# A change to a kernel

A Trainium2 kernel in raw Bass. Each change is traced through the code before it is run; then its result is given, and at the end why.

## The inputs

From the reference program:

~~~python
kernel_name = 'mk_prb_d1_jaxref_r4_40b166'
_drawn_inputs = setup_inputs
def setup_inputs(seed: int=0):
    np.random.seed(seed)
    _w = jnp.asarray
    def _L0_attn_setup():
        import jax, jax.numpy as jnp
        import numpy as np
        import math
        FACTOR = 1
        key = jax.random.key(seed)
        x = jax.random.normal(key, (8, 128, 1024), dtype=jnp.float32)
        return {'x': x}
    _L0_attn_in = _L0_attn_setup()
    def _L0_ffn_setup():
        import jax, jax.numpy as jnp
        import numpy as np
        _TRIPLES = [(1, 2, 3), (1, 4, 5), (1, 7, 6), (2, 4, 6), (2, 5, 7), (3, 4, 7), (3, 6, 5)]
        def _oct_struct():
            S = np.zeros((8, 8, 8), np.float32)
            S[0, 0, 0] = 1.0
            for i in range(1, 8):
                S[0, i, i] = 1.0
                S[i, 0, i] = 1.0
                S[i, i, 0] = -1.0
            for a, b, c in _TRIPLES:
                for x, y, z in ((a, b, c), (b, c, a), (c, a, b)):
                    S[x, y, z] = 1.0
                    S[y, x, z] = -1.0
            return jnp.asarray(S)
        S_OCT = _oct_struct()
        N_EMBD = 1024
        HIDDEN = 2732
        def ternary_dequant(W):
            scale = jnp.mean(jnp.abs(W))
            Wq = scale * jnp.clip(jnp.round(W / scale), -1.0, 1.0)
            return W + jax.lax.stop_gradient(Wq - W)
        def oct_ternary_linear(xp, W):
            Wq = ternary_dequant(W)
            M = jnp.einsum('jik,jod->koid', S_OCT, Wq)
            return jnp.einsum('...id,koid->...ko', xp, M)
        key = jax.random.key(seed)
        k1, k2, k3, k4 = jax.random.split(key, 4)
        B, T = (2, 512)
        d8, h8 = (N_EMBD // 8, HIDDEN // 8)
        std_in = 1.0 / np.sqrt(N_EMBD)
        std_h = 1.0 / np.sqrt(HIDDEN)
        return {'x': jax.random.normal(k1, (B, T, N_EMBD), jnp.float32), 'w_gate': jax.random.normal(k2, (8, h8, d8), jnp.float32) * std_in, 'w_up': jax.random.normal(k3, (8, h8, d8), jnp.float32) * std_in, 'w_down': jax.random.normal(k4, (8, d8, h8), jnp.float32) * std_h}
    _L0_ffn_in = _L0_ffn_setup()
    _d = {'L0_attn_x': _L0_attn_in['x'], 'L0_ffn_w_gate': _L0_ffn_in['w_gate'], 'L0_ffn_w_up': _L0_ffn_in['w_up'], 'L0_ffn_w_down': _L0_ffn_in['w_down']}
    _x0 = _d['L0_attn_x']
    _d['L0_attn_x'] = jax.random.normal(jax.random.fold_in(jax.random.key(seed), 1), (1, 2048, 1024), dtype=_x0.dtype)
    del _x0
    return _d
def setup_inputs(seed=0):
    import zlib
    import numpy as np
    out = dict(_drawn_inputs(seed))
    spreads = {}
    factors = {}
    for name, (base, spread) in spreads.items():
        noise = np.random.default_rng([zlib.crc32(name.encode()), seed]).standard_normal(out[name].shape)
        drawn = base * np.exp(spread * noise) if base else spread * noise
        out[name] = jnp.asarray(drawn.astype(out[name].dtype))
    for name, factor in factors.items():
        out[name] = (out[name] * factor).astype(out[name].dtype)
    return out
~~~

## The kernel

This version passes the check below. Parts that the changes do not touch are left out, as marked.

~~~python
def octonion_ffn_attention_kernel(nc, x, w_gate, w_up, w_down, dft, lag, out):
    import concourse.bass as bass
    from concourse import mybir
    from contextlib import ExitStack
    F32, F16, I32 = mybir.dt.float32, mybir.dt.float16, mybir.dt.int32
    ALU, ACT, AX = mybir.AluOpType, mybir.ActivationFunctionType, mybir.AxisListType
    P = 128
    ROWS, D = x.shape
    NJ, HB, DB = w_gate.shape
    NC = 3
    CH = -(-HB // NC)
    WIDE = tuple(len(range(c, HB, NC)) for c in range(NC))
    T = 256
    NT = T // P
    G = ROWS // T
    NTILE = ROWS // P
    N_W = NJ * HB * DB
    EPS = 1e-5
    XS = 512.0
    HS = 2.0 ** -7
    POWER = 1.0 / 4096.0
    MARGIN = 112.0
    LAG_SCALE = 16.0
    NL = lag.shape[2]
    NQ = dft.shape[1]
    TOP = 6
    STEPS = 35
    FEW = 64
    UP_SPECTRAL = (((0, 0, 10), (0, 11, 12), (1, 1, 13), (1, 10, 11), (2, 4, 8), (2, 15, 14), (3, 5, 15), (3, 14, 9)),
                   ((0, 6, 12), (0, 7, 8), (1, 12, 13), (1, 13, 9), (2, 2, 14), (2, 3, 10), (3, 8, 15), (3, 9, 11)))
    UP_TERMS = (((0, 18, 1), (0, 19, 5), (1, 20, 3), (1, 23, 6), (2, 16, 2), (2, 21, 4), (3, 17, 7), (3, 22, 0)),
                ((0, 19, 1), (0, 20, 6), (1, 18, 4), (1, 23, 2), (2, 21, 0), (2, 22, 5), (3, 16, 7), (3, 17, 3)))
    DOWN_SPECTRAL = (((0, 2, 9), (0, 9, 13), (1, 3, 12), (1, 8, 8), (2, 6, 11), (2, 13, 15), (3, 7, 14), (3, 12, 10)),
                     ((0, 0, 15), (0, 11, 8), (1, 1, 9), (1, 10, 14), (2, 4, 13), (2, 15, 10), (3, 5, 11), (3, 14, 12)))
    DOWN_TERMS = (((0, 20, 2), (0, 23, 7), (1, 16, 1), (1, 17, 5), (2, 18, 3), (2, 21, 4), (3, 19, 6), (3, 22, 0)),
                  ((0, 21, 2), (0, 24, 4), (1, 19, 0), (1, 20, 7), (2, 22, 5), (2, 23, 1), (3, 18, 6), (3, 25, 3)))
    UP_EIGHTS = ((16, 0, 1, 1), (17, 1, 3, -1), (20, 4, 2, 1), (22, 6, 2, -1))
    DOWN_EIGHTS = ((16, 0, 4, 1), (20, 4, 2, -1), (22, 6, 2, 1), (24, 0, 2, -1))
    NS, NSD = 24, 26
    DIRECTS = 2
    product = {(0, i): (i, 1) for i in range(NJ)}
    product.update({(i, 0): (i, 1) for i in range(NJ)})
    product.update({(i, i): (0, -1) for i in range(1, NJ)})
    for a, b, c in ((1, 2, 3), (1, 4, 5), (1, 7, 6), (2, 4, 6), (2, 5, 7), (3, 4, 7), (3, 6, 5)):
        for i, j, k in ((a, b, c), (b, c, a), (c, a, b)):
            product[i, j], product[j, i] = (k, 1), (k, -1)
    DIRECT = [[(k // 2, j, 4 * (i % 2) + i // 2, -sign if k == 6 else sign) for (j, i), (k, sign) in product.items() if k % 2 == Y] for Y in range(2)]
    neg_no = {(0, 0): 0, (1, 0): 1, (0, 1): 2, (1, 1): 3}
    opening = ((("T", 0, 0), 0), (("X", 0, 0), 1), (("X", 0, 1), 2), (("G", 0, 0, 0), 3), (("G", 0, 0, 1), 0), (("T", 1, 0), 1), (("T", 0, 2), 2),
               (("T", 1, 2), 1), (("U", 0, 0, 0), 3), (("F", 0), 0), (("T", 0, 1), 1), (("U", 0, 0, 1), 2), (("T", 1, 1), 1),
               (("X", 1, 0), 3), (("G", 0, 1, 0), 0), (("T", 2, 0), 1), (("X", 1, 1), 2), (("G", 0, 1, 1), 3), (("T", 2, 1), 1),
               (("U", 0, 1, 0), 0), (("T", 2, 2), 1), (("U", 0, 1, 1), 2))
    OPEN = len(opening)
    units = [u for u, _ in opening]
    units += [("G", 0, 2, 0), ("U", 0, 2, 0), ("G", 0, 2, 1), ("U", 0, 2, 1), ("F", 1)]
    for g in range(1, G):
        for c in range(NC):
            units += [("G", g, c, 0)]
            if c == 1 or c == 2 and g < G - 1:
                units += [("N", g - 1, c - 1)]
            units += [("U", g, c, 0)]
            if c and g < G - 1:
                units += [("X", g + 1, c - 1)]
            units += [("G", g, c, 1), ("U", g, c, 1)]
            if c == 2 and g < G - 1:
                units += [("F", g + 1)]
    units += [("N", G - 2, 1)] + [("-", i) for i in range(4)] + [("N", G - 1, 0), ("N", G - 1, 1), ("-", 4), ("R",)]
    N = len(units)
    inner = {u: ("x", "gate", "up", "f", "next")[i] for g in range(1, G - 1)
             for i, u in enumerate((("X", g + 1, 1), ("G", g, 2, 1), ("U", g, 2, 1), ("F", g + 1), ("G", g + 1, 0, 0)))}
    inner.update({("U", g, 2, 0): "first" for g in range(1, G - 1)})
    inner.update({u: "ahead" for u in [("U", G - 1, 2, 0)]})
    place = {u: n for n, u in enumerate(units)}
    bank = [b for _, b in opening] + [(n - OPEN + 3) % 4 for n in range(OPEN, N)]
    owner = {u: ([units[i] for i in range(n - 1, -1, -1) if bank[i] == bank[n] and units[i][0] != "-"] + [None])[0] for n, u in enumerate(units)}
    def is_direct(u):
        return u[0] in "GU" and u[1] == 0 and u[2] < DIRECTS
    def rank(kinds, direct=(False, True)):
        return {u: i for i, u in enumerate(u for u in units if u[0] in kinds and is_direct(u) in direct)}
    prod_no = rank("GUN")
    sums_no = rank("GUN", (False,))
    quad_no = rank("GUNX", (False,))
    x_no, f_no, t_no = rank("X"), rank("F"), rank("T")
    slots_no = {("T", *t): i for i, t in enumerate(((0, 2), (1, 0), (1, 2), (0, 1), (1, 1), (2, 0), (2, 1), (2, 2)))}
    eights_no = {("T", *t): i for i, t in enumerate(((0, 2), (1, 2), (2, 0), (2, 1), (2, 2), (0, 0), (1, 0), (0, 1), (1, 1)))}
    g_no, u_no, n_no = rank("G"), rank("U"), rank("N")
    LAST = len(u_no) - 1
    halves, free_after = {}, {(G - 1, NC - 1): [("U", G - 2, NC - 1, 1)]}
    spare = [(i, None) for i in range(8)]
    for u in units:
        if u[0] == "U" and u[3] == 0 and u[1:3] != (G - 1, NC - 1):
            two = sorted(spare[:2])
            spare = spare[2:]
            halves[u[1:3]] = tuple(i for i, _ in two)
            free_after[u[1:3]] = [n for _, n in two if n]
        if u[0] == "N":
            spare += [(halves[u[1], c][u[2]], u) for c in range(NC) if (u[1], c) in halves]
    sum_at, var_at, rstd_at, norm_at, dot_at, dot_sum_at, power_at, refine_at = {}, {}, {}, {}, {}, {}, {}, {}
    for g in range(2, G):
        a, b = g - 2, g - 1
        if g == 2:
            power_at[u_no["U", 0, 1, 0]] = g
        else:
            sum_at[place["G", b, 0, 0]] = g
            var_at[place["U", b, 0, 0]], var_at[place["G", b, 0, 1]] = (g, 0), (g, 1)
            power_at[u_no["U", b - 1, 2, 1]] = g
        refine_at[place["G", b, 1, 0]] = g
        norm_at[place["N", b - 1, 0]] = g
        dot_at[u_no["U", b, 1, 1]] = g
        dot_sum_at[place["N", b - 1, 1] + 1] = g
    rstd_at[0] = 1
    silu_at, product_at = {}, {}
    lags_at = {place[u] + 2: u for u in f_no if u[1] == 1}
    x_sums = {place[u] + 1: u for u in x_no if u[1] > 1}
    for u in g_no:
        if place[u] >= OPEN:
            silu_at[place[u] + (3 if u == ("G", 0, 2, 0) else 2)] = u
    for u in u_no:
        if place[u] >= OPEN:
            product_at[place[u] + 2] = u
    high_at = {OPEN + 1: ("U", 0, 1, 1)}
    round_at = {OPEN + 1: ("U", 0, 1, 0), OPEN + 4: ("U", 0, 1, 1)}
    z_at = {}
    for u in u_no:
        _, g, c, Y = u
        if place[u] >= OPEN:
            late = 6 if g == 0 or c == 2 else 4 if (c, Y, g) == (1, 0, G - 1) else 5
            if (g, c) == (G - 1, NC - 1):
                late = 4 + 3 * (1 - Y)
            high_at[place[u] + 3] = u
            round_at[place[u] + late] = u
    for _, g, t in n_no:
        z_at[place["N", g, t] + (t if g == G - 1 else 1 if t == 0 else 2 if g == G - 2 else 3)] = (g, t)
    bound_at = place["N", G - 1, 1]
    ctx = ExitStack()
    with ctx:
        def sb(name, shape, dt):
            return ctx.enter_context(nc.sbuf_tensor(name, shape, dt))
        def sem(name):
            return ctx.enter_context(nc.semaphore(name))
        wg = sb("wg", [P, NC, NS, P], F16)
        wu = sb("wu", [P, NC, NS, P], F16)
        wd = sb("wd", [P, NSD, NC, DB], F16)
        xop = sb("xop", [P, 2, 2 * NJ, 2, T], F16)
        hop = sb("hop", [P, 8, 2 * NJ, 2, P], F16)
        hx = sb("hx", [P, 4, 4, T], F32)
        hs = sb("hs", [CH, 8, T], F32)
        pk = sb("pk", [P, 2, 2, T], F32)
        bd = sb("bd", [P, 2, 2, T], F32)
        xr = sb("xr", [P, NT, D], F32)
        zx = sb("zx", [P, NT, D], F32)
        junk = sb("junk", [P, D], F16)
        dj = sb("dj", [P, D // 2], F16)
        fold1 = sb("fold1", [P, T], F16)
        pw = sb("pw", [P, NQ, T], F16)
        dft_sb = sb("dft_sb", [P, NQ, NQ * P], F16)
        lag_sb = sb("lag_sb", [P, NQ, NL], F16)
        ident = sb("ident", [P, P], F32)
        ones = sb("ones", [P, P], F32)
        few = sb("few", [P, 24], F32)
        sums = sb("sums", [P, 12], F32)
        asum = sums[:, :].rearrange("p (m i) -> p m i", i=4)
        tot, thr = few[:, 6:9], few[:, 9:12]
        gsc, ngsc, hsc, nhsc, osc, nosc, fs = [few[:, i:i + 1] for i in range(12, 19)]
        gsc4, ngsc4, hsc4, nhsc4 = [few[:, i:i + 1] for i in range(19, 23)]
        sm = sb("sm", [P, NTILE], F32)
        nm = sb("nm", [P, NTILE], F32)
        vr = sb("vr", [P, NTILE], F32)
        r0 = sb("r0", [P, NT], F32)
        hv = sb("hv", [P, NT], F32)
        one_half = sb("one_half", [P, 1], F32)
        rr = sb("rr", [P, NT], F32)
        rs = sb("rs", [P, NTILE], F32)
# ... lines 174 to 202 left out
        acc = ctx.enter_context(nc.psum_tensor("acc", [P, 4, 2, 512], F32))
        def bank_pair(n, rows=P):
            return acc[0:rows, bank[n], :, :]
# ... lines 206 to 212 left out
        x_mm = sem("x_mm"); spec_mm = sem("spec_mm"); term_mm = sem("term_mm"); part_mm = sem("part_mm"); part_out = sem("part_out"); dft_mm = sem("dft_mm"); lag_mm = sem("lag_mm"); flag_mm = sem("flag_mm")
        copied = sem("copied"); l1_done = sem("l1_done"); y_done = sem("y_done")
        xhi_done = sem("xhi_done"); neg_done = sem("neg_done"); xhs_done = sem("xhs_done"); xlo_done = sem("xlo_done"); x_ready = sem("x_ready"); fold_done = sem("fold_done")
# ... lines 216 to 226 left out
        def operand(g, c, t, form, level):
            rows = slice(0, WIDE[c])
            if (g, c) == (G - 1, NC - 1):
                return xop[rows, G % 2, form, level, P * t:P * (t + 1)]
            return hop[rows, halves[g, c][t], form, level, :]
        def dot_room(g, t):
            return xop[:, g % 2, 4 + 2 * t:6 + 2 * t, :, :].rearrange("p f l t -> p (f l t)").bitcast(F32)
        def last_operands(t, first, level):
            return xop[0:CH, G % 2, first:first + 4, level, P * t:P * (t + 1)]
        def half_of(g, c, first, level):
            if (g, c) == (G - 1, NC - 1):
                return by_tile(xop[0:CH, G % 2, first:first + 4, level, :])
            a, b = halves[g, c]
            return hop[0:CH, a:b + 1:b - a, first:first + 4, level, :]
        def by_tile(a):
            return a.rearrange("p i (b t) -> p b i t", t=P)
# ... lines 243 to 247 left out
            def last_rows(m, w):
                sp.dma_start(stage[m][112:113, :].rearrange("p (j e) -> p j e", j=NJ),
                             w[:, NC * 112:NC * 113, :].rearrange("j (p c) d -> p j (c d)", c=NC)).then_inc(w_in[m], 16)
                sp.dma_start(stage[m][113:114, :].rearrange("p (j e) -> p j e", j=NJ)[:, :, 0:2 * DB],
                             w[:, NC * 113:HB, :].rearrange("j (p c) d -> p j (c d)", c=2)).then_inc(w_in[m], 16)
# ... lines 253 to 266 left out
            def load_x(g):
                sp.wait_ge(x_mm, x_no["X", g - 1, 1] + 1)
                sp.wait_ge(dot_done, NT * g)
                for t in range(NT):
                    sp.dma_start(xr[:, t, :], x_rows[NT * g + t, :, :]).then_inc(x_in[t], 16)
# ... lines 272 to 295 left out
        def _(pe):
            pe.wait_ge(const_done, 2)
            def bank_free(u):
                kind = u[0]
                if kind == "G":
                    pe.wait_ge(silu_done, g_no[u] + 1)
                elif kind == "U":
                    pe.wait_ge(h_done, u_no[u] + 1)
                elif kind == "N":
                    pe.wait_ge(out_done, n_no[u] + 1)
                elif kind == "X":
                    pe.wait_ge(x_ready, x_no[u] + 1)
                elif kind == "F":
                    pe.wait_ge(bound_done, f_no[u] + 1)
                elif kind == "T":
                    pe.wait_ge(tern_done, 2 * t_no[u] + 2)
                    if u == ("T", 1, 1):
                        pe.wait_ge(total_read, 3)
                elif kind == "R":
                    pe.wait_ge(flag_done, 1)
            def take_banks(u):
                if owner[u]:
                    bank_free(owner[u])
            def sums_ready(u):
                t = ("T", "GU".index(u[0]), u[2])
                if t == ("T", 0, 0):
                    pe.wait_ge(first_slots, 1)
                else:
                    pe.wait_ge(slots_done, slots_no[t] + 1)
            def eights_ready(u):
                pe.wait_ge(eights_done, eights_no["T", "GU".index(u[0]), u[2]] + 1)
            def gate_up(n, u, which):
                kind, g, c, Y = u
                wm = wg if kind == "G" else wu
                first = True
                if which == 0:
                    seen = set()
                    for i, (s, slot, form) in enumerate(UP_SPECTRAL[Y]):
                        for level in range(2):
                            last = nc.tensor.matmul(acc[:, bank[n], s // 2, T * (s % 2):T * (s % 2 + 1)], wm[:, c, slot, :],
                                                    xop[:, g % 2, form, level, :], start=s // 2 not in seen, stop=i % 4 == 3 and level == 1)
                            seen.add(s // 2)
                    last.then_inc(spec_mm, 1)
# ... lines 339 to 344 left out
            def direct(u, half, quads=(0, 1), part=None, more=False):
                kind, g, c, Y = u
                n, m = place[u], "GU".index(kind)
                if half == 0 and 0 in quads and not more:
                    take_banks(u)
                if not more:
                    pe.wait_ge(tern_done, 2 * t_no["T", m, c] + (1 if part == 0 else 2))
                elif part == 1:
                    pe.wait_ge(tern_done, 2 * t_no["T", m, c] + 2)
                terms = sorted((e for e in DIRECT[Y] if e[0] // 2 == half and e[2] // 4 in quads), key=lambda e: (-e[3], e[0]))
                if part is not None:
                    terms = [e for e in terms if part == (2 if e[3] < 0 else e[1] // 4)]
                for i, (s, j, form, sign) in enumerate(terms):
# ... lines 358 to 362 left out
                    for level in range(2):
                        last = nc.tensor.matmul(acc[0:CH, bank[n], half, T * (s % 2):T * (s % 2 + 1)], w,
                                                xop[:, 0, form, level, :], start=0 in quads and not more and i == 0 and level == 0,
                                                stop=i == len(terms) - 1 and level == 1, skip_group_check=more or 0 not in quads)
                if half == 1 and 1 in quads:
                    last.then_inc(term_mm, 1)
            def idle_work(k):
                for _ in range(k):
                    nc.tensor.transpose(acc[:, 3, 1, 0:P], ident[:, :], ident[:, :])
            def x_unit(u):
                take_banks(u)
                pe.wait_ge(norm_done, NT * u[1] + NT)
                for i in range(4):
                    for t in range(NT):
                        j = 2 * i + u[2]
                        last = nc.tensor.transpose(acc[:, bank[place[u]], i // 2, T * (i % 2) + P * t:T * (i % 2) + P * (t + 1)],
                                                   xr[:, t, DB * j:DB * (j + 1)], ident[:, :])
                last.then_inc(x_mm, 1)
# ... lines 381 to 392 left out
            def lags(u):
                pe.wait_ge(power_done, f_no[u] + 1)
                for t in range(NT):
                    for m in range(NQ):
                        last = nc.tensor.matmul(acc[:, bank[place[u]], 1, NL * t:NL * (t + 1)], pw[:, m, P * t:P * (t + 1)], lag_sb[:, m, :],
                                                start=t == 0 and m == 0, stop=t == NT - 1 and m == NQ - 1)
                last.then_inc(lag_mm, 1)
            def weights(u, components=range(NJ)):
                _, m, c = u
                if 0 in components:
                    take_banks(u)
                    if c == 0:
                        pe.wait_ge(w_in[m], 48 if m < 2 else 16)
                elif m == 0 and c == 0:
                    pe.wait_ge(gate_rest, 16)
                for j in components:
# ... lines 409 to 416 left out
            def total(m, u):
                pe.wait_ge(abs_done[m], 4 if m == 0 else 1)
                nc.tensor.matmul(acc[:, bank[place[u]], 0, P - 4:P], ones[:, :], asum[:, m, :], start=True, stop=True).then_inc(total_mm, 1)
            def down(n, u, which, chunks=range(NC), banks=(0, 1), spots=range(4)):
# ... lines 421 to 423 left out
                for c in chunks:
# ... lines 425 to 428 left out
                    for Y in range(2):
                        for i, (s, slot, form) in enumerate(table[Y]):
                            for level in range(2) if s // 2 in banks and s in spots else ():
                                at = T * (s % 2) + P * Y
                                dst = last_quarter[:, at:at + P] if spots == (0,) else acc[:, bank[n], s // 2, at:at + P]
                                last = nc.tensor.matmul(dst, operand(g, c, t, form, level),
                                                        wd[0:WIDE[c], slot, c, :], start=which == 0 and c == 0 and s // 2 not in seen,
                                                        stop=c == NC - 1 and Y == 1 and i % 4 == (1 if spots == (0,) else 3) and level == 1,
                                                        skip_group_check=which == 1)
                                seen.add(s // 2)
                if which == 1 and u == ("N", G - 1, 1) and spots != (0,):
                    last.then_inc(part_mm, 1)
                elif NC - 1 in chunks and (1 in banks or spots == (0,)):
                    last.then_inc(spec_mm if which == 0 else term_mm, 1)
            idle_work(32)
# ... lines 444 to 475 left out
            x_unit(("X", 1, 1))
            direct(("G", 0, 1, 1), 0)
            weights(("T", 2, 1))
            direct(("G", 0, 1, 1), 1)
            direct(("U", 0, 1, 0), 0)
            weights(("T", 2, 2))
            direct(("U", 0, 1, 0), 1)
            direct(("U", 0, 1, 1), 0)
            direct(("U", 0, 1, 1), 1)
            def second_half(v, banks=(0, 1)):
                if v[0] in "GU":
                    if v[3] == 0 and v[1:3] in ((0, 2), (1, 0), (1, 1)):
                        eights_ready(v)
                    pe.wait_ge(y_done, 4 * quad_no[v] + 4)
                    gate_up(place[v], v, 1)
                elif v[0] == "N":
                    pe.wait_ge(y_done, 4 * quad_no[v] + 4)
                    down(place[v], v, 1, banks=banks)
            for n in range(OPEN, N + 2):
                at = inner.get(units[n]) if n < N else None
                if at == "f":
                    second_half(units[n - 2])
                if n < N:
                    u = units[n]
                    kind = u[0]
                    if kind in "GUNR":
                        take_banks(u)
                    if kind in "GU":
                        if u[3] == 0 and u[1:3] in ((0, 2), (1, 0), (1, 1)):
                            sums_ready(u)
                        if kind == "G" and u[1] and u[2:] == (0, 0):
                            pe.wait_ge(x_ready, 2 * u[1] + 2)
                        gate_up(n, u, 0)
                    elif kind == "N":
                        if u == ("N", 0, 0):
                            pe.wait_ge(slots_done, len(slots_no))
                            pe.wait_ge(eights_done, eights_no["T", 2, 2] + 1)
                        if u[1] < G - 1:
                            down(n, u, 0)
                        elif u[2] == 0:
                            down(n, u, 0, (0, 1))
                            pe.wait_ge(tail_ready, NT)
                            down(n + 1, units[n + 1], 0, (0,))
                            down(n, u, 0, (2,))
                        else:
                            down(n, u, 0, (1, 2))
                    elif kind == "X":
                        x_unit(u)
                    elif kind == "F":
                        spectrum(u)
                    elif kind == "R":
                        pe.wait_ge(flag_sum, 1)
                        nc.tensor.matmul(acc[:, bank[n], 0, 0:1], ones[:, :], fs[:, :], start=True, stop=True).then_inc(flag_mm, 1)
                if at == "next":
                    lags(units[n - 1])
                if at == "x":
                    second_half(units[n - 2], (0,))
                elif at == "gate":
                    second_half(units[n - 3], (1,))
                    second_half(units[n - 2])
                elif n >= 2 and units[n - 2] == ("N", G - 1, 1):
                    second_half(units[n - 2], (1,))
                    down(n - 2, units[n - 2], 1, spots=(1,))
                    down(n - 2, units[n - 2], 1, spots=(0,))
                elif n == place["U", 0, 2, 1]:
                    second_half(("G", 0, 2, 0))
                    second_half(units[n - 2])
                elif at != "f" and n >= OPEN + 2 and n != place["G", 0, 2, 1]:
                    second_half(units[n - 2])
                if n in lags_at:
                    lags(lags_at[n])
        @block.scalar
        def _(act):
            act.wait_ge(const_done, 2)
            nc.scalar.activation(junk[:, 0:1], ones[:, 0:1], ACT.Silu).then_inc(table_in, 1)
            act.wait_ge(table_in, 1)
            def dump(g):
                return pk[:, :, :, :].rearrange("p a i t -> p (a i t)") if g == 2 else junk[:, :]
            def row_sum(g, t):
                k = NT * g + t
                act.wait_ge(x_in[t], 16 * (g + 1))
                act.wait_ge(sum_done, k - 1)
                act.wait_ge(var_done, NT * g)
                if g == 2:
                    act.wait_ge(l1_done, 16)
                nc.scalar.activation(dump(g), xr[:, t, :], ACT.Copy, accum_out=sm[:, k:k + 1]).then_inc(sum_done, 1)
                if t == NT - 1:
                    act.wait_ge(sum_done, k)
                    nc.scalar.activation(nm[:, NT * g:NT * g + NT], sm[:, NT * g:NT * g + NT], ACT.Copy, scale=-1.0 / D).then_inc(mean_done, 1)
            def row_var(g, t):
                k = NT * g + t
                act.wait_ge(mean_done, g)
                act.wait_ge(sum_done, NT * g + 1)
                act.wait_ge(var_done, k)
                nc.scalar.activation(dump(g), xr[:, t, :], ACT.Square, bias=nm[:, k:k + 1], accum_out=vr[:, k:k + 1]).then_inc(var_done, 1)
            def dot_sums(g):
                for t in range(NT):
                    k = NT * g + t
                    act.wait_ge(dot_mult, k - 2 * NT + 1)
                    act.wait_ge(dot_done, k)
                    nc.scalar.activation(dj[:, :], dot_room(g, t), ACT.Copy, accum_out=dots[:, k:k + 1]).then_inc(dot_done, 1)
            def scale_var(g):
                two = slice(NT * g, NT * g + NT)
                act.wait_ge(var_done, NT * g + NT)
                act.wait_ge(ln_done, g)
                nc.scalar.activation(hv[:, :], vr[:, two], ACT.Copy, scale=-0.5 / D, bias=-0.5 * EPS).then_inc(scaled, 1)
                act.wait_ge(scaled, 2 * (g - 2) + 1)
                nc.scalar.activation(vr[:, two], vr[:, two], ACT.Copy, scale=1.0 / D, bias=EPS).then_inc(scaled, 1)
            def refine(g):
                two = slice(NT * g, NT * g + NT)
                i = 7 * (g - 2)
                act.wait_ge(power_of, g - 1)
                act.wait_ge(half_set, 1)
                nc.scalar.activation(rr[:, :], r0[:, :], ACT.Square).then_inc(refined, 1)
                act.wait_ge(refined, i + 1)
                for t in range(NT):
                    nc.scalar.activation(rr[:, t:t + 1], rr[:, t:t + 1], ACT.Identity, bias=one_half[:, :], scale=hv[:, t:t + 1]).then_inc(refined, 1)
                for t in range(NT):
                    k = NT * g + t
                    act.wait_ge(refined, i + 2 + t)
                    nc.scalar.activation(rs[:, k:k + 1], rr[:, t:t + 1], ACT.Identity, bias=r0[:, t:t + 1], scale=r0[:, t:t + 1]).then_inc(refined, 1)
                for t in range(NT):
                    k = NT * g + t
                    act.wait_ge(refined, i + 4 + t)
                    nc.scalar.activation(nmrs[:, k:k + 1], nm[:, k:k + 1], ACT.Copy, scale=rs[:, k:k + 1]).then_inc(refined, 1)
                nc.scalar.activation(onep[:, two], rs[:, two], ACT.Copy, bias=1.0).then_inc(ln_done, 1)
            def normalise(g, t):
                k = NT * g + t
                act.wait_ge(ln_done, g + 1)
                nc.scalar.activation(xr[:, t, :], xr[:, t, :], ACT.Identity, bias=nmrs[:, k:k + 1], scale=rs[:, k:k + 1]).then_inc(norm_done, 1)
            def absolute_gate(half):
                act.wait_ge(zeroed, 1)
                if half == 0:
                    act.wait_ge(w_in[0], 48)
                else:
                    act.wait_ge(gate_rest, 16)
                quarter = NJ * NC * DB // 4
                cols = slice((2 * half + 1) * quarter, (2 * half + 2) * quarter)
                nc.scalar.activation(abs_junk[0:CH, cols], stage[0][0:CH, cols], ACT.Abs, accum_out=asum[0:CH, 0, 2 + half:3 + half]).then_inc(abs_done[0], 1)
# ... lines 615 to 641 left out
            def negate(u):
                _, m, c = u
                act.wait_ge(tern_done, 2 * t_no[u] + 2)
                if u == ("T", 1, 1):
                    act.wait_ge(var_done, 2 * NT)
                nc.scalar.activation(negated[m, c][:, :, 0:WIDE[c]], (wg, wu)[m][:, c, 2 * NJ:3 * NJ, 0:WIDE[c]], ACT.Copy, scale=-1.0).then_inc(neg_done, 1)
            def eights(u):
# ... lines 649 to 651 left out
                if u == ("T", 0, 0):
                    act.wait_ge(first_pairs, 1)
                elif m < 2:
                    act.wait_ge(pairs_done, slots_no[u] + 1)
                if m < 2 and c < DIRECTS:
# ... lines 657 to 665 left out
                last.then_inc(eights_done, 1)
            def odd_two(u):
                q = quad_no[u]
                rows = CH if u[0] in "GU" else P
                pair = bank_pair(place[u], rows)
                if q >= 2:
                    act.wait_ge(l1_done, 4 * q - 4)
                if u == ("G", 0, 2, 0):
                    act.wait_ge(var_done, 3 * NT)
                if u[0] == "X":
                    act.wait_ge(x_mm, x_no[u] + 1)
                    if u[1] == 0:
                        act.wait_ge(xlo_done, x_no[u] + 1)
                else:
                    act.wait_ge(spec_mm, sums_no[u] + 1)
                nc.scalar.activation(pk[0:rows, q % 2, :, :], pair[:, :, T:2 * T], ACT.Copy, scale=XS if u[0] == "X" else 1.0).then_inc(copied, 1)
            def x_high(u):
                act.wait_ge(x_mm, x_no[u] + 1)
                if u[1] > 1 and u[2] == 1:
                    act.wait_ge(dot_done, NT * u[1] + NT)
                nc.scalar.activation(xop[:, u[1] % 2, 4 * u[2]:4 * u[2] + 4, 0, :], bank_pair(place[u]).rearrange("p b (i t) -> p (b i) t", t=T),
                                     ACT.Copy, scale=XS).then_inc(xhi_done, 1)
            def x_sums_high(u):
                act.wait_ge(y_done, 4 * quad_no[u] + 4)
                nc.scalar.activation(xop[:, u[1] % 2, NJ + 4 * u[2]:NJ + 4 * u[2] + 4, 0, :],
                                     bank_pair(place[u]).rearrange("p b (i t) -> p (b i) t", t=T), ACT.Copy).then_inc(xhs_done, 1)
            def power(u):
                act.wait_ge(dft_mm, f_no[u] + 1)
                nc.scalar.activation(pw[:, :, :].rearrange("p m t -> p (m t)"), acc[:, bank[place[u]], 0, :], ACT.Square, scale=POWER).then_inc(power_done, 1)
# ... lines 695 to 743 left out
            negate(("T", 0, 0))
            odd_two(("X", 0, 0))
            odd_two(("X", 0, 1))
            absolute(1)
            x_sums_high(("X", 0, 0))
# ... lines 749 to 766 left out
            h_high(("U", 0, 0, 0))
            odd_two(("X", 1, 0))
            x_high(("X", 1, 0))
            h_sums_high(("U", 0, 0, 0))
            negate(("T", 1, 1))
            signs(("T", 2, 0))
            x_sums_high(("X", 1, 0))
            silu(("G", 0, 1, 0))
            odd_two(("X", 1, 1))
            x_high(("X", 1, 1))
            h_high(("U", 0, 0, 1))
            eights(("T", 0, 2))
            h_sums_high(("U", 0, 0, 1))
            signs(("T", 2, 1))
            x_sums_high(("X", 1, 1))
            eights(("T", 1, 2))
            silu(("G", 0, 1, 1))
            row_sum(2, 0)
            row_sum(2, 1)
            eights(("T", 2, 0))
            signs(("T", 2, 2))
            row_var(2, 0)
            row_var(2, 1)
            scale_var(2)
            eights(("T", 2, 1))
            eights(("T", 2, 2))
            h_high(("U", 0, 1, 0))
            eights(("T", 0, 0))
            eights(("T", 1, 0))
            eights(("T", 0, 1))
            for n in range(OPEN, N + 8):
                if n in dot_sum_at:
                    dot_sums(dot_sum_at[n])
                if n in norm_at:
                    normalise(norm_at[n], 0)
                    normalise(norm_at[n], 1)
                if n in z_at:
                    g, t = z_at[n]
                    k = NT * g + t
                    act.wait_ge(zx_in[t], 16 * (g + 1))
                    act.wait_ge(onep_done, min(g + 1, 2))
                    nc.scalar.activation(zx[:, t, :], zx[:, t, :], ACT.Identity, bias=nmrs[:, k:k + 1], scale=onep[:, k:k + 1]).then_inc(z_done, 1)
                early = n < N and inner.get(units[n]) in ("first", "up", "ahead")
                if early and inner[units[n]] == "ahead":
                    odd_two(units[n])
                if n in round_at:
                    h_sums_high(round_at[n])
                if early and inner[units[n]] != "ahead":
                    odd_two(units[n])
                if n in refine_at:
                    refine(refine_at[n])
                if n in high_at:
                    h_high(high_at[n])
                if 2 <= n < N and units[n - 2] == ("U", G - 1, NC - 1, 1):
                    for b in range(2):
                        act.wait_ge(tail_mult, b + 1)
                        nc.scalar.activation(hx[0:CH, LAST % 4, 2 * b + 1, :], last_h[:, 2 * b + 1, :], ACT.Copy).then_inc(tail_odd, 1)
                if n < N:
                    u = units[n]
                    if u[0] in "GUNX" and not early:
                        odd_two(u)
                    if u[0] == "X":
                        x_high(u)
                    if u[0] == "F":
                        power(u)
                if n in x_sums:
                    x_sums_high(x_sums[n])
                if n in silu_at:
                    silu(silu_at[n])
                if n == OPEN + 1:
                    eights(("T", 1, 1))
                if n in sum_at:
                    row_sum(sum_at[n], 0)
                    row_sum(sum_at[n], 1)
                if n in var_at:
                    row_var(*var_at[n])
                    if var_at[n][1] == NT - 1:
                        scale_var(var_at[n][0])
            act.wait_ge(flag_done, 1)
            rows_left = act.value_load(flag[0:1, 0:1])
            with act.If(rows_left > 0):
                act.wait_ge(out_st, 16 * NTILE + 32)
                with act.Fori(0, NTILE) as n:
                    act.dma_start(slow_x[:, :], x[bass.ds(P * n, P), :]).then_inc(s_sem["x_in"], 16)
                    act.dma_start(slow_out[:, :], out[bass.ds(P * n, P), :]).then_inc(s_sem["x_in"], 16)
                    act.wait_ge(s_sem["ex_in"], n + 1)
                    nc.scalar.activation(slow_w[:, :], slow_corr[:, :], ACT.Exp, bias=slow_neg[:, :]).then_inc(s_sem["act"], 1)
                    act.wait_ge(s_sem["ob"], n + 1)
                    act.dma_start(out[bass.ds(P * n, P), :], slow_out[:, :]).then_inc(s_sem["st"], 16)
                    act.wait_ge(s_sem["st"], 16 * n + 16)
                    act.nop()
            act.nop()
        @block.vector
        def _(dve):
            count = [0]
            def link(ins):
                count[0] += 1
                ins.then_inc(chain, 1)
                dve.wait_ge(chain, count[0])
            dve.wait_ge(zeroed, 1)
            def thresholds(m, u):
                dve.wait_ge(total_mm, m + 1)
                nc.vector.tensor_reduce(tot[:, m:m + 1], acc[:, bank[place[u]], 0, P - 4:P], AX.X, ALU.add).then_inc(total_read, 1)
                dve.wait_ge(total_read, m + 1)
                nc.vector.tensor_scalar_mul(thr[:, m:m + 1], tot[:, m:m + 1], 0.5 / N_W).then_inc(thr_done[m], 1)
                dve.wait_ge(thr_done[m], 1)
            def up_scales():
                nc.vector.tensor_scalar_mul(gsc[:, :], thr[:, 0:1], 0.5 / XS)
                nc.vector.tensor_scalar_mul(ngsc[:, :], thr[:, 0:1], -0.5 / XS)
                nc.vector.tensor_scalar_mul(gsc4[:, :], thr[:, 0:1], 2.0 / XS)
                nc.vector.tensor_scalar_mul(ngsc4[:, :], thr[:, 0:1], -2.0 / XS)
                link(nc.vector.reciprocal(hsc[:, :], thr[:, 0:1]))
                nc.vector.tensor_scalar_mul(nhsc[:, :], hsc[:, :], -HS / (8.0 * XS))
                nc.vector.tensor_scalar_mul(hsc4[:, :], hsc[:, :], HS / (2.0 * XS))
                link(nc.vector.tensor_scalar_mul(nhsc4[:, :], hsc[:, :], -HS / (2.0 * XS)))
                nc.vector.tensor_scalar_mul(hsc[:, :], hsc[:, :], HS / (8.0 * XS)).then_inc(scales_done, 1)
                dve.wait_ge(scales_done, 1)
            def out_scales():
                link(nc.vector.tensor_scalar(osc[:, :], thr[:, 0:1], thr[:, 1:2], 2.0 / HS, ALU.mult, ALU.mult))
                link(nc.vector.tensor_tensor(osc[:, :], osc[:, :], thr[:, 2:3], ALU.mult))
                link(nc.vector.tensor_scalar_mul(nosc[:, :], osc[:, :], -1.0))
            def weights_of(u):
                _, m, c = u
                rows, cols = (P, WIDE[c]) if m < 2 else (WIDE[c], DB)
                return rows, cols, (wg, wu)[m][:, c, 2 * NJ:3 * NJ, 0:cols] if m < 2 else wt[t_no[u] % 2][0:rows, :, 0:cols]
            def ternary(u):
                _, m, c = u
                k, n = t_no[u], place[u]
                rows, cols, val = weights_of(u)
                for b in range(2):
                    dve.wait_ge(sign_done, 2 * k + b + 1)
                    nc.vector.scalar_tensor_tensor(val[:, 4 * b:4 * b + 4, :],
                                                   acc[0:rows, bank[n], b, :].rearrange("p (j d) -> p j d", j=4)[:, :, 0:cols],
                                                   thr[0:rows, m:m + 1], wt[k % 2][0:rows, 4 * b:4 * b + 4, 0:cols], ALU.is_gt, ALU.min).then_inc(tern_done, 1)
# ... lines 901 to 921 left out
            def dot(g, t):
                k = NT * g + t
                dve.wait_ge(norm_done, NT * g + NT)
                if k:
                    dve.wait_ge(dot_done, k)
                nc.vector.scalar_tensor_tensor(dj[:, :], xr[:, t, 0:D // 2], 1.0, xr[:, t, D // 2:D], ALU.mult, ALU.mult,
                                               accum_out=dots[:, k:k + 1]).then_inc(dot_done, 1)
# ... lines 929 to 938 left out
            def quad_parts(n, u):
                kind, q = u[0], quad_no[u]
                pair = bank_pair(n, P if kind in "NX" else CH)
                rows = pair.shape[0]
                four = [pair[:, i // 2, T * (i % 2):T * (i % 2 + 1)] for i in range(4)]
                odd = [pk[0:rows, q % 2, i, :] for i in range(2)]
                room = [bd[0:rows, q % 2, i, :] for i in range(2)]
                return four, odd, room
            def first_adds(n, u, last=True):
                kind, q = u[0], quad_no[u]
                (p0, p1, p2, _), (o1, o3), (b, d) = quad_parts(n, u)
                if kind == "X" and u[2] == 1:
                    b, d = d, b
                dve.wait_ge(copied, q + 1)
                if q >= 2:
                    dve.wait_ge(y_done, 4 * q - 4)
                if kind == "X":
                    nc.vector.scalar_tensor_tensor(b, p2, XS, o3, ALU.mult, ALU.add).then_inc(l1_done, 1)
                    dve.wait_ge(xlo_done, x_no[u] + 1)
                    nc.vector.scalar_tensor_tensor(p1, p0, XS, o1, ALU.mult, ALU.subtract).then_inc(l1_done, 1)
                    nc.vector.scalar_tensor_tensor(d, p2, XS, o3, ALU.mult, ALU.subtract).then_inc(l1_done, 1)
                    dve.wait_ge(l1_done, 4 * q + 2)
                    nc.vector.scalar_tensor_tensor(p0, p0, XS, o1, ALU.mult, ALU.add).then_inc(l1_done, 1)
                else:
                    nc.vector.tensor_tensor(b, p2, o3, ALU.add).then_inc(l1_done, 1)
                    nc.vector.tensor_tensor(p1, p0, o1, ALU.subtract).then_inc(l1_done, 1)
                    nc.vector.tensor_tensor(d, p2, o3, ALU.subtract).then_inc(l1_done, 1)
                    if last:
                        last_first_add(n, u)
            def last_first_add(n, u):
                (p0, _, _, _), (o1, _), _ = quad_parts(n, u)
                dve.wait_ge(l1_done, 4 * quad_no[u] + 2)
                nc.vector.tensor_tensor(p0, p0, o1, ALU.add).then_inc(l1_done, 1)
            def second_adds(n, u):
                kind, q = u[0], quad_no[u]
                (p0, p1, p2, p3), _, (b, d) = quad_parts(n, u)
                dve.wait_ge(l1_done, 4 * q + 3)
# ... lines 976 to 979 left out
                if kind == "N":
# ... lines 981 to 986 left out
                    nc.vector.tensor_tensor(last_quarter if u == ("N", G - 1, 1) else p0, p0, b, ALU.add).then_inc(y_done, 1)
                elif kind == "X":
                    nc.vector.scalar_tensor_tensor(p3, p1, -1.0, d, ALU.mult, ALU.add).then_inc(y_done, 1)
                    dve.wait_ge(l1_done, 4 * q + 4)
# ... lines 991 to 996 left out
                    nc.vector.tensor_tensor(p0, p0, b, ALU.add).then_inc(y_done, 1)
                elif u[3] == 0:
                    nc.vector.scalar_tensor_tensor(p3, p1, -1.0, d, ALU.mult, ALU.subtract).then_inc(y_done, 1)
                    dve.wait_ge(l1_done, 4 * q + 4)
# ... lines 1001 to 1037 left out
            def x_low(u):
                four = bank_pair(place[u]).rearrange("p b (i t) -> p (b i) t", t=T)
                at = 4 * u[2]
                dve.wait_ge(xhi_done, x_no[u] + 1)
                nc.vector.scalar_tensor_tensor(xop[:, u[1] % 2, at:at + 4, 1, :], four, XS, xop[:, u[1] % 2, at:at + 4, 0, :], ALU.mult, ALU.subtract).then_inc(xlo_done, 1)
            def x_adds(u):
                first_adds(place[u], u)
                second_adds(place[u], u)
            def x_sums_low(u):
                at = NJ + 4 * u[2]
                dve.wait_ge(xhs_done, x_no[u] + 1)
                nc.vector.tensor_tensor(xop[:, u[1] % 2, at:at + 4, 1, :], bank_pair(place[u]).rearrange("p b (i t) -> p (b i) t", t=T),
                                        xop[:, u[1] % 2, at:at + 4, 0, :], ALU.subtract).then_inc(x_ready, 1)
            def product(u):
                m = u_no[u]
                dve.wait_ge(term_mm, prod_no[u] + 1)
                dve.wait_ge(silu_done, m + 1)
                scale = ((hsc4, nhsc4) if is_direct(u) else (hsc, nhsc))[u[3]]
                nc.vector.scalar_tensor_tensor(hx[0:CH, m % 4, :, :], hx[0:CH, m % 4, :, :], scale[0:CH, :],
                                               bank_pair(place[u], CH).rearrange("p b (i t) -> p (b i) t", t=T), ALU.mult, ALU.mult).then_inc(h_done, 1)
            def least(u):
                dve.wait_ge(lag_mm, f_no[u] + 1)
                nc.vector.tensor_reduce(dmin[:, NT * u[1]:NT * u[1] + NT], acc[:, bank[place[u]], 1, :].rearrange("p (t l) -> p t l", t=NT),
                                        AX.X, ALU.min).then_inc(bound_done, 1)
# ... lines 1062 to 1080 left out
            def absolute_gate(half):
                if half == 0:
                    dve.wait_ge(w_in[0], 48)
                else:
                    dve.wait_ge(gate_rest, 16)
                quarter = NJ * NC * DB // 4
                cols = slice(2 * half * quarter, (2 * half + 1) * quarter)
                nc.vector.tensor_reduce(asum[0:CH, 0, half:half + 1], stage[0][0:CH, cols], AX.X, ALU.add, apply_absolute_value=True).then_inc(abs_done[0], 1)
# ... lines 1089 to 1100 left out
            nc.vector.tensor_scalar_mul(nm[:, 0:NT], sm[:, 0:NT], -1.0 / D).then_inc(first_mean, 1)
            absolute_gate(0)
            dve.wait_ge(ln_done, 1)
            nc.vector.tensor_scalar(xr[:, 1, :], xr[:, 1, :], nm[:, 1:2], rs[:, 1:2], ALU.add, ALU.mult).then_inc(norm_done, 1)
            absolute_gate(1)
            thresholds(0, ("T", 0, 0))
            x_low(("X", 0, 0))
            ternary(("T", 0, 0))
            x_low(("X", 0, 1))
            up_scales()
            x_adds(("X", 0, 0))
            x_adds(("X", 0, 1))
            x_sums_low(("X", 0, 0))
            x_sums_low(("X", 0, 1))
            dot(0, 0)
            dot(0, 1)
            thresholds(1, ("T", 1, 0))
            ternary(("T", 1, 0))
            ternary(("T", 0, 2))
            weight_slots(("T", 0, 2))
            ternary(("T", 1, 2))
            weight_slots(("T", 1, 0))
            weight_slots(("T", 1, 2))
            product(("U", 0, 0, 0))
            ternary(("T", 0, 1))
            weight_slots(("T", 0, 1))
            least(("F", 0))
            ternary(("T", 1, 1))
            thresholds(2, ("T", 1, 1))
            product(("U", 0, 0, 1))
            x_low(("X", 1, 0))
            x_adds(("X", 1, 0))
            ternary(("T", 2, 0))
            x_sums_low(("X", 1, 0))
            dot(1, 0)
            dot(1, 1)
            x_low(("X", 1, 1))
            x_adds(("X", 1, 1))
            ternary(("T", 2, 1))
            x_sums_low(("X", 1, 1))
            weight_slots(("T", 1, 1))
            weight_slots(("T", 2, 0))
            weight_slots(("T", 2, 1))
            ternary(("T", 2, 2))
            product(("U", 0, 1, 0))
            weight_slots(("T", 2, 2))
            out_scales()
            product(("U", 0, 1, 1))
            for n in range(OPEN, N + 2):
                u = units[n] if n < N else ("",)
                kind = u[0]
                if kind == "X":
                    x_low(u)
                at = inner.get(u)
                if n >= OPEN + 2 and units[n - 2][0] == "F":
                    least(units[n - 2])
                late = u == ("U", 0, 2, 1) or u in quad_no and u[0] == "G" and u[1] and u[2:] == (2, 0)
                if u in quad_no:
                    first_adds(n, u, not late)
                if kind == "X":
                    second_adds(n, u)
                if n in product_at and at != "gate":
                    v = product_at[n]
                    if u_no[v] < LAST:
                        product(v)
                    else:
                        dve.wait_ge(term_mm, prod_no[v] + 1)
                        dve.wait_ge(silu_done, LAST + 1)
                        split_last(v)
                if late:
                    last_first_add(n, u)
                v = units[n - 2] if n >= OPEN + 2 else ("",)
                if v[0] == "N" and at != "x":
                    output(v)
                if at == "gate":
                    output(units[n - 3])
                if u in sums_no:
                    second_adds(n, u)
                if at == "gate":
                    product(product_at[n])
                if kind == "R":
                    dve.wait_ge(flag_mm, 1)
                    nc.vector.tensor_copy(flag[:, :], acc[:, bank[n], 0, 0:1]).then_inc(flag_done, 1)
                if n in x_sums:
                    x_sums_low(x_sums[n])
                if n == bound_at:
                    bound()
            dve.wait_ge(flag_done, 1)
            rows_left = dve.value_load(flag[0:1, 0:1])
            with dve.If(rows_left > 0):
                with dve.Fori(0, ROWS // P) as n:
                    step = [0]
                    def then(ins):
                        step[0] += 1
                        ins.then_inc(s_sem["dve"], 1)
                        dve.wait_ge(s_sem["dve"], STEPS * n + step[0])
                        dve.sem_inc(dve_tick, 1)
                    col = lambda i: slow_st[:, i:i + 1]
                    xx = slow_xx[:, 0:D]
                    dve.wait_ge(s_sem["x_in"], 32 * n + 32)
                    then(nc.vector.tensor_reduce(col(0), slow_x, AX.X, ALU.add))
                    then(nc.vector.tensor_scalar_mul(col(1), col(0), 1.0 / D))
                    then(nc.vector.tensor_scalar(slow_acc, slow_x, col(1), None, ALU.subtract))
                    then(nc.vector.scalar_tensor_tensor(slow_junk, slow_acc, 1.0, slow_acc, ALU.mult, ALU.mult, accum_out=col(2)))
                    then(nc.vector.tensor_scalar(col(3), col(2), 1.0 / D, EPS, ALU.mult, ALU.add))
                    then(nc.vector.tensor_scalar(col(5).bitcast(I32), col(3).bitcast(I32), 1, None, ALU.arith_shift_right))
                    then(nc.vector.tensor_copy(col(6), col(5).bitcast(I32)))
                    then(nc.vector.tensor_scalar(col(6), col(6), -1.0, float(0x5F3759DF), ALU.mult, ALU.add))
                    then(nc.vector.tensor_copy(col(5).bitcast(I32), col(6)))
                    for _ in range(4):
                        then(nc.vector.tensor_tensor(col(6), col(5), col(5), ALU.mult))
                        then(nc.vector.tensor_tensor(col(6), col(6), col(3), ALU.mult))
                        then(nc.vector.tensor_scalar(col(6), col(6), -0.5, 1.5, ALU.mult, ALU.add))
# ... lines 1214 to 1243 left out
        def _(pool):
# ... lines 1245 to 1279 left out
            rstd(0)
            first = wg[:, 0, :, 0:WIDE[0]]
            two = first[:, 2 * NJ:3 * NJ, :].rearrange("p (b i v) d -> p b i v d", b=2, i=2)
            s = tt[1][:, :, :, 0:WIDE[0]]
            pool.wait_ge(tern_done, 2)
# ... lines 1285 to 1287 left out
            for op, (a, alu) in enumerate(((0, ALU.add), (0, ALU.subtract), (1, ALU.add), (1, ALU.subtract))):
                last = nc.gpsimd.tensor_tensor(first[:, 4 * op:4 * op + 4, :].rearrange("p (b v) d -> p b v d", b=2),
                                               s[:, a:a + 1, :, :].broadcast_to([P, 2, 2, WIDE[0]]), s[:, 2:4, :, :], alu)
            last.then_inc(first_slots, 1)
# ... lines 1292 to 1325 left out
def kernel(L0_attn_x, L0_ffn_w_gate, L0_ffn_w_up, L0_ffn_w_down):
# ... lines 1327 to 1330 left out
    L, P = 1024, 128
# ... lines 1332 to 1349 left out
    args = [nc.dram_tensor(n, a.shape, _mybir.dt.from_np(a.dtype), kind="ExternalInput").ap() for n, a in arrays.items()]
    out = nc.dram_tensor("out_y", (2048, L), _mybir.dt.float32, kind="ExternalOutput").ap()
# ... lines 1352 to 1355 left out
~~~

## The check

Each version is built for the chip and then run in the instruction-level simulator with its race detector on. The run must end, and the outputs must be finite and agree with the reference within bounds. A version can fail by a data race, a semaphore race, a deadlock, NaN or inf, wrong values, a read of memory that it has not written, or a refusal by the build. The simulator fills memory that was never written with NaN and refuses most reads of bytes that still belong to an earlier tile.

## Change 1, to the kernel above

~~~diff
--- before.py
+++ after.py
@@ -70,6 +70,7 @@
              for i, u in enumerate((("X", g + 1, 1), ("G", g, 2, 1), ("U", g, 2, 1), ("F", g + 1), ("G", g + 1, 0, 0)))}
     inner.update({("U", g, 2, 0): "first" for g in range(1, G - 1)})
     inner.update({u: "ahead" for u in [("U", G - 1, 2, 0)]})
+    late_adds = [("U", 0, 2, 1)] + [("G", g, 1, 1) for g in range(1, G)]
     place = {u: n for n, u in enumerate(units)}
     bank = [b for _, b in opening] + [(n - OPEN + 3) % 4 for n in range(OPEN, N)]
     owner = {u: ([units[i] for i in range(n - 1, -1, -1) if bank[i] == bank[n] and units[i][0] != "-"] + [None])[0] for n, u in enumerate(units)}
@@ -823,10 +824,11 @@
                         nc.scalar.activation(hx[0:CH, LAST % 4, 2 * b + 1, :], last_h[:, 2 * b + 1, :], ACT.Copy).then_inc(tail_odd, 1)
                 if n < N:
                     u = units[n]
-                    if u[0] in "GUNX" and not early:
+                    if u[0] in "GUN" and not early:
                         odd_two(u)
                     if u[0] == "X":
                         x_high(u)
+                        odd_two(u)
                     if u[0] == "F":
                         power(u)
                 if n in x_sums:
@@ -1154,7 +1156,7 @@
                 at = inner.get(u)
                 if n >= OPEN + 2 and units[n - 2][0] == "F":
                     least(units[n - 2])
-                late = u == ("U", 0, 2, 1) or u in quad_no and u[0] == "G" and u[1] and u[2:] == (2, 0)
+                late = u in late_adds
                 if u in quad_no:
                     first_adds(n, u, not late)
                 if kind == "X":
~~~

### Trace

1. Hunks in order.
   - A new list `late_adds` holds ("U",0,2,1) and ("G",g,1,1) for g = 1..7.
   - In the ACT loop an X unit now runs `x_high(u)` before `odd_two(u)`. This touches the X unit's PSUM pair, `xop`, `pk`, `xhi_done` and `copied`.
   - In the DVE loop `late` becomes `u in late_adds`, so the deferred fourth first-add (`l1_done`) moves from ("G",g,2,0) to ("G",g,1,1).

2. Numbers. ROWS = 2048, so G = 8 and OPEN = 22. Units 22..26 are the rest of group 0's G and U units plus F1. Then come G100 at 27, U100 28, G101 29, U101 30, G110 31, N00 32, U110 33, ("X",2,0) 34, G111 35, U111 36. The pair index of place 34 is (34-22+3)%4 = 3. For ("X",2,0), `x_no` = 4 and `quad_no` = 15; G111 has `quad_no` 16.

3. Late adds: can the new place hang? At n = 35, `first_adds(35, G111, False)` makes three increments, bringing `l1_done` to 67. `product_at[35]` is U110, and its product waits for `term_mm` and `silu_done`. PE issues U110's second half at its own n = 35, after G111's first half; that needs U110's `y_done`, which DVE produced at n = 33. ACT's next copy, q = 17, needs `l1_done` 4*17-4 = 64, already met without the deferred add. No cycle appears in the printed lines; the body of `silu` is left out.

4. Is the fourth increment still made before it is used? `last_first_add` waits for 4*16+2 = 66 and then brings the count to 68. `second_adds` follows in the `u in sums_no` branch and needs 67, then 68. For g = 7 there is no X unit, and the same order holds around whatever product falls there. ("G",g,2,0) now takes the ordinary `if last:` branch, which waits 4q+2 itself. The increments stay in q order, so this hunk is sound.

5. Names: `late_adds` is built from G before the blocks. The tail value `u = ("",)` compares false against the list, so no index is taken.

6. ACT/DVE handshake for X: does the swap make a circular wait? `x_high` needs `x_mm`, and for half 1 also `dot_done`. DVE's `x_low` needs only `xhi_done`, and `first_adds` then needs `copied`, given by the following `odd_two`. `odd_two` for q = 15 needs `l1_done` 56, which is older work. The chain goes x_high, then x_low and odd_two, then first_adds. It progresses.

7. Data bytes: `odd_two` reads the odd quarters of the pair and writes `pk[:, 1]`. The first DVE write into that pair, `scalar_tensor_tensor(p1, p0, ...)`, sits behind `dve.wait_ge(copied, q + 1)`. No byte is overwritten too early.

8. Banks, though: what separates `odd_two` from `x_low`? Formerly ACT's in-order queue ran the copy, then `x_high`, whose `xhi_done` increment released `x_low`; ACT had finished both of these reads of the pair. Now `xhi_done` reaches 5 as `x_high` completes, and DVE passes `dve.wait_ge(xhi_done, x_no[u] + 1)` and reads all of `bank_pair(place[u])`. ACT meanwhile starts `nc.scalar.activation(pk[...], pair[:, :, T:2 * T], ...)` on the same two 2 KiB banks, all 128 partitions.

9. Does a wait inside `odd_two` close it? The guard is `if u[1] == 0: act.wait_ge(xlo_done, x_no[u] + 1)`, and u[1] is 2 here. The remaining waits are `l1_done` 56 and `x_mm` 5, both older than `x_low`. The guard for group 0 has no byte hazard to protect, since both sides only read the pair; its use is keeping the two engines off one bank. The opening's ("X",1,*) calls keep the copy before `x_high`.

10. Does read against read matter? The Trainium skill's PSUM page says ScalarE and VectorE accesses to one bank and quadrant at once collide, reads against reads included, with wrong data in the readers. Overlap is near certain: each instruction covers 512 or 1024 elements per partition, and both become ready when `x_high` ends. It recurs for ("X",2,1) and on through ("X",7,1).

11. Weighing. The late-add hunk holds. The ACT swap leaves two same-bank reads on different engines with nothing ordering them, first at ("X",2,0), place 34. Values would be finite and right if reads were harmless, so the first expected failure is a PSUM bank conflict reported as a data race. The remaining doubt is whether the detector counts two reads.

Verdict before the run: it fails with a data race (chance of passing: 10 in 100).

### Result

The version failed with a data race.

~~~text
PsumBankConflict: PSUM bank conflict (core 0): DVE READ(acc) and the earlier Activation READ(acc) both use PSUM bank 6, partitions 0-31, and nothing orders them: the earlier instruction is Activation instruction #147 and engine DVE is only synchronized with Activation instructions through #146.
Prior Instruction I-7773 : ACT Activation wait:S[x_mm]>=5 out=[dt.float32@pk_set+512:[[1024, 128], [1, 512]]] in=[dt.float32@acc_set+3328:[[4096, 128], [512, 2], [1, 256]], 0, 512, 0] func=ActivationFunctionType.Copy  update:S[copied]++1
Current Instruction I-9303 : DVE TensorScalarPtr wait:S[xhi_done]>=5 out=[dt.float16@xop_set+256:[[16384, 128], [512, 4], [1, 256]]] in=[dt.float32@acc_set+3072:[[4096, 128], [1, 1024]], 512, dt.float16@xop_set:[[16384, 128], [512, 4], [1, 256]]] op0=AluOpType.mult reverse0=False op1=AluOpType.subtract reverse1=False apply_transpose=False is_tensor_scalar_addr=False is_scalar_tensor_tensor=True is_tensor_tensor_scan=False negate_second_output=False  update:S[xlo_done]++1
~~~

## Trying a fix

Steps 8 and 9 found this fault: `odd_two` for ("X",2,0) is the ACT read awaiting `x_mm` 5, and `x_low` the DVE read awaiting `xhi_done` 5, meeting in bank 6. Groups 2 to 7 need group 0's `xlo_done` wait; group 1 still copies first.

~~~diff
--- before.py
+++ after.py
@@ -676,5 +676,5 @@
                 if u[0] == "X":
                     act.wait_ge(x_mm, x_no[u] + 1)
-                    if u[1] == 0:
+                    if u[1] != 1:
                         act.wait_ge(xlo_done, x_no[u] + 1)
                 else:
~~~

The copy now starts only after `x_low` has read the pair, and `first_adds` still waits for `copied`, so the pair has one reader at a time in groups 2 to 7. The new risk is a circular wait: ACT at place n needs DVE through place n-1 and then `x_low`, which runs first at n and needs only `x_high`. Group 1 is exempt, so its copy cannot wait on its own successor. The left-out bodies leave some doubt. Chance of passing: 88 in 100.

The patched version passed the check.

The pass confirms that `x_low` and the later copy in `odd_two` no longer meet in one bank, and that the added wait brings no deadlock; the patched version was not run on a chip. The patch cures the fault and keeps `x_high` first. ACT gives up its freedom to go on before `x_low` ends. By the printed lines, a wait for `copied` in `x_low`, for groups above 0, would also order them; that was not run. No run tested the late-add hunk alone.

## Why change 1 failed

The rule comes from the Trainium skill's PSUM page: two engines may not access one bank and quadrant together, reads included. Before the change, ScalarE's strict FIFO put the copy in front of `x_high`, so the increment that let VectorE in came after both of ACT's reads.

On a chip. By the skill page a chip is harmed too: on overlap it raises `PSUM_COLLISION` and the colliding reads mostly return wrong data, which here would enter `xop` or `pk` (not run).

The trace in hindsight. The forecast of a data race was right. Steps 8 and 9 decided it and hold. The result settles the doubt in step 11: the detector does count two reads. Step 6 is right that the swap alone makes no circular wait, and the patched version shows that adding the wait makes none either. The late-add hunk, cleared in steps 3 and 4, stays in the patched version. Step 3 left the body of `silu` open, and step 4's wait for 68 in `second_adds` for ("G", 1, 1, 1) rests on left-out lines.

To carry over. When a change reorders an engine's accesses to one bank and quadrant of PSUM, check which of them carries the increment that lets another engine in there. An access moved behind it needs an order of its own against the other engine's access, even where both only read.
